# A change to a kernel

A Trainium2 kernel in raw Bass. Each change is traced through the code before it is run; then its result is given, and at the end why.

## The inputs

From the reference program:

~~~python
kernel_name = 'mk_dlrm_tower_d1_rec_r8_85b2f7'
~~~

The reference program's inputs, by name, type and shape:

~~~text
r_dense_features: float32 [512, 128]
ids: int32 [512, 26]
tbl_0: float32 [1250, 128]
tbl_1: float32 [1250, 128]
tbl_2: float32 [125000, 128]
tbl_3: float32 [1000, 128]
tbl_4: float32 [1250, 128]
tbl_5: float32 [12500, 128]
tbl_6: float32 [1000, 128]
tbl_7: float32 [1250, 128]
tbl_8: float32 [12500, 128]
tbl_9: float32 [12500, 128]
tbl_10: float32 [1250, 128]
tbl_11: float32 [1250, 128]
tbl_12: float32 [12500, 128]
tbl_13: float32 [1000, 128]
tbl_14: float32 [1250, 128]
tbl_15: float32 [12500, 128]
tbl_16: float32 [1250, 128]
tbl_17: float32 [1000, 128]
tbl_18: float32 [12500, 128]
tbl_19: float32 [1000, 128]
tbl_20: float32 [1250, 128]
tbl_21: float32 [1250, 128]
tbl_22: float32 [12500, 128]
tbl_23: float32 [1250, 128]
tbl_24: float32 [1250, 128]
tbl_25: float32 [1000, 128]
W_top1: float32 [607, 512]
b_top1: float32 [512]
W_top2: float32 [512, 256]
b_top2: float32 [256]
W_top3: float32 [256, 1]
~~~

## The kernel

This version passes the check below.

~~~python
from contextlib import ExitStack
import concourse.bass as bass
from concourse import mybir
F32 = mybir.dt.float32
I32 = mybir.dt.int32
ALU = mybir.AluOpType
ACT = mybir.ActivationFunctionType
P = 128
QUAD = 4
ROWS = P // QUAD
def interaction_tower(nc, x_T, ids, tables, w_pairs, w_dense, b1, w2, b2, w3, out):
    D, B = x_T.shape
    _, TILES, F = ids.shape
    H1, H2 = w2.shape[1] * P, w2.shape[2]
    KT = w_pairs.shape[1]
    M1, M2 = H1 // P, H2 // P
    GROUPS = [list(range(a, min(a + 4, F))) for a in range(0, F, 4)]
    NG = len(GROUPS)
    QS = P // QUAD
    UNITS = 2
    QU = QS // UNITS
    GBANKS = 3
    NMAX = 256
    MLP = {1: (0, 2 * P), 2: (2 * P, P), 3: (3 * P, P)}
    mlp_nr = {t: n for n, t in enumerate(sorted(MLP))}
    with ExitStack() as ctx:
        def sb(name, shape, dt=F32):
            return ctx.enter_context(nc.sbuf_tensor(name, shape, dt))
        def psum(name, shape):
            return ctx.enter_context(nc.psum_tensor(name, shape, F32))
        def sem(name):
            return ctx.enter_context(nc.semaphore(name))
        ids_sb = sb("ids_sb", [P, TILES, F], I32)
        rows = sb("rows", [P, TILES, F, D])
        feat = sb("feat", [P, B, F + 1])
        prod = sb("prod", [P, KT, B])
        xT = sb("xT", [P, B])
        ident = sb("ident", [P, P])
        wp = sb("wp", [P, KT, H1])
        wd2 = sb("wd2", [P, 2, H1])
        wd = sb("wd", [P, H1])
        w2s = sb("w2s", [P, M1, H2])
        w3s = sb("w3s", [P, M2])
        b1s = sb("b1s", [P, M1])
        b2s = sb("b2s", [P, M2])
        h1 = sb("h1", [P, M1, NMAX])
        h2 = sb("h2", [P, M2, NMAX])
        y = sb("y", [1, B])
        turned = psum("turned", [P, 2, 512])
        gram = psum("gram", [P, GBANKS, 512])
        h1p = psum("h1p", [P, 2, 512])
        h2p = psum("h2p", [P, 512])
        ids_in = sem("ids_in")
        x_in = sem("x_in")
        wd_in = sem("wd_in")
        wp_in = sem("wp_in")
        w2_in = sem("w2_in")
        small_in = sem("small_in")
        gathered = [[sem(f"gathered_{t}_{k}") for k in range(NG)] for t in range(TILES)]
        ident_zero = sem("ident_zero")
        ident_ready = sem("ident_ready")
        pads_zero = sem("pads_zero")
        wd_ready = sem("wd_ready")
        dense_feat = sem("dense_feat")
        turn_done = sem("turn_done")
        feat_ready = sem("feat_ready")
        gram_done = sem("gram_done")
        prod_ready = sem("prod_ready")
        h1_done = sem("h1_done")
        h1_ready = sem("h1_ready")
        h2_done = sem("h2_done")
        h2_ready = sem("h2_ready")
        y_done = sem("y_done")
        y_ready = sem("y_ready")
        y_out = sem("y_out")
        block = ctx.enter_context(nc.Block())
        @block.sync
        def _(sp):
            sp.dma_start(ids_sb[:], ids).then_inc(ids_in, 16)
            sp.dma_start(xT[:], x_T).then_inc(x_in, 16)
            sp.dma_start(wd2[:], w_dense).then_inc(wd_in, 16)
            sp.dma_start(wp[:], w_pairs).then_inc(wp_in, 16)
            sp.dma_start(w2s[:], w2).then_inc(w2_in, 16)
            sp.dma_start(b1s[:], b1).then_inc(small_in, 16)
            sp.dma_start(b2s[:], b2).then_inc(small_in, 16)
            sp.dma_start(w3s[:], w3).then_inc(small_in, 16)
            sp.wait_ge(y_ready, len(MLP))
            sp.dma_start(out, y[:]).then_inc(y_out, 16)
            sp.wait_ge(y_out, 16)
        @block.gpsimd
        def _(pool):
            nc.gpsimd.memset(ident[:], 0.0).then_inc(ident_zero, 1)
            pool.wait_ge(ident_zero, 1)
            nc.gpsimd.affine_select(out=ident[:], in_=ident[:], compare_op=ALU.not_equal, fill=1.0, base=0,
                                    pattern=[[-1, P]], channel_multiplier=1).then_inc(ident_ready, 1)
            pool.wait_ge(ids_in, 16)
            for t in range(TILES):
                for k, group in enumerate(GROUPS):
                    for f in group:
                        pool.indirect_dma_start(
                            out=rows[:, t, f, :], out_offset=None, in_=tables[f],
                            in_offset=bass.IndirectOffsetOnAxis(ap=ids_sb[:, t, f:f + 1], axis=0),
                        ).then_inc(gathered[t][k], 16)
        @block.tensor
        def _(pe):
            def turn(t, k):
                n = t * NG + k
                pe.wait_ge(gathered[t][k], 16 * len(GROUPS[k]))
                if n >= 2:
                    pe.wait_ge(feat_ready, n - 1)
                for i, f in enumerate(GROUPS[k]):
                    last = nc.tensor.transpose(turned[:, n % 2, i * P:(i + 1) * P], rows[:, t, f, :], ident[:])
                last.then_inc(turn_done, 1)
            def products(t, u):
                n = t * UNITS + u
                pe.wait_ge(feat_ready, (t + 1) * NG)
                if n >= GBANKS:
                    pe.wait_ge(prod_ready, n - GBANKS + 1)
                for q in range(QU):
                    for j in range(QUAD):
                        s = t * P + j * QS + u * QU + q
                        last = nc.tensor.matmul(gram[j * ROWS:j * ROWS + F, n % GBANKS, q * F:(q + 1) * F],
                                                feat[:, s, 0:F], feat[:, s, 1:F + 1], start=True, stop=True,
                                                tile_position=(0, j * ROWS))
                last.then_inc(gram_done, 1)
            def layer1(t, half):
                n, (s0, N) = mlp_nr[t], MLP[t]
                pe.wait_ge(prod_ready, (t + 1) * UNITS)
                if n:
                    pe.wait_ge(h1_ready, M1 * (n - 1) + 2 * half + 2)
                for m in (2 * half, 2 * half + 1):
                    to = h1p[:, half, (m % 2) * NMAX:(m % 2) * NMAX + N]
                    cols = slice(m * P, (m + 1) * P)
                    nc.tensor.matmul(to, wd[:, cols], xT[:, s0:s0 + N], start=True, stop=False)
                    for k in range(KT):
                        K = ROWS * min(QUAD, F - QUAD * k)
                        last = nc.tensor.matmul(to, wp[0:K, k, cols], prod[0:K, k, s0:s0 + N],
                                                start=False, stop=(k == KT - 1))
                last.then_inc(h1_done, 1)
            def layer2(t):
                n, (s0, N) = mlp_nr[t], MLP[t]
                pe.wait_ge(h1_ready, M1 * (n + 1))
                if n:
                    pe.wait_ge(y_ready, n)
                for m in range(M2):
                    for k in range(M1):
                        last = nc.tensor.matmul(h2p[:, m * NMAX:m * NMAX + N], w2s[:, k, m * P:(m + 1) * P],
                                                h1[:, k, 0:N], start=(k == 0), stop=(k == M1 - 1))
                last.then_inc(h2_done, 1)
            def layer3(t):
                n, (s0, N) = mlp_nr[t], MLP[t]
                pe.wait_ge(h2_ready, n + 1)
                for k in range(M2):
                    last = nc.tensor.matmul(h2p[0:1, 0:N], w3s[:, k:k + 1], h2[:, k, 0:N],
                                            start=(k == 0), stop=(k == M2 - 1))
                last.then_inc(y_done, 1)
            def behind(t, k):
                if k < UNITS:
                    products(t, k)
                elif t in MLP:
                    if k == 2:
                        if mlp_nr[t] == 0:
                            pe.wait_ge(wd_ready, 1)
                            pe.wait_ge(wp_in, 16)
                        layer1(t, 0)
                    elif k == 3:
                        layer1(t, 1)
                    elif k == 4:
                        if mlp_nr[t] == 0:
                            pe.wait_ge(w2_in, 16)
                        layer2(t)
                    elif k == 5:
                        layer3(t)
            pe.wait_ge(ident_ready, 1)
            for t in range(TILES):
                for k in range(NG):
                    turn(t, k)
                    if t == 0 and k == 0:
                        pe.wait_ge(dense_feat, 1)
                    if t:
                        behind(t - 1, k)
            for k in range(NG):
                behind(TILES - 1, k)
        @block.scalar
        def _(act):
            def copy_turned(t, k):
                n, g = t * NG + k, len(GROUPS[k])
                f0 = GROUPS[k][0] + 1
                act.wait_ge(turn_done, n + 1)
                nc.scalar.copy(feat[:, t * P:(t + 1) * P, f0:f0 + g].rearrange("p s f -> p f s"),
                               turned[:, n % 2, 0:g * P].rearrange("p (f s) -> p f s", s=P)).then_inc(feat_ready, 1)
            def relu1(t, half):
                n, (s0, N) = mlp_nr[t], MLP[t]
                act.wait_ge(h1_done, 2 * n + half + 1)
                if n:
                    act.wait_ge(h2_done, n)
                for m in (2 * half, 2 * half + 1):
                    nc.scalar.activation(h1[:, m, 0:N], h1p[:, half, (m % 2) * NMAX:(m % 2) * NMAX + N],
                                         ACT.Relu, bias=b1s[:, m:m + 1]).then_inc(h1_ready, 1)
            def relu2(t):
                n, (s0, N) = mlp_nr[t], MLP[t]
                act.wait_ge(h2_done, n + 1)
                if n:
                    act.wait_ge(y_done, n)
                for m in range(M2):
                    last = nc.scalar.activation(h2[:, m, 0:N], h2p[:, m * NMAX:m * NMAX + N],
                                                ACT.Relu, bias=b2s[:, m:m + 1])
                last.then_inc(h2_ready, 1)
            def copy_y(t):
                n, (s0, N) = mlp_nr[t], MLP[t]
                act.wait_ge(y_done, n + 1)
                nc.scalar.copy(y[:, s0:s0 + N], h2p[0:1, 0:N]).then_inc(y_ready, 1)
            def behind(t, k):
                if t in MLP:
                    if k == 2:
                        relu1(t, 0)
                    elif k == 3:
                        relu1(t, 1)
                    elif k == 4:
                        relu2(t)
                    elif k == 5:
                        copy_y(t)
            act.wait_ge(x_in, 16)
            nc.scalar.copy(feat[:, :, 0], xT[:]).then_inc(dense_feat, 1)
            act.wait_ge(small_in, 48)
            for t in range(TILES):
                for k in range(NG):
                    copy_turned(t, k)
                    if t:
                        behind(t - 1, k)
            for k in range(NG):
                behind(TILES - 1, k)
        @block.vector
        def _(dve):
            nc.vector.memset(prod[:], 0.0).then_inc(pads_zero, 1)
            dve.wait_ge(wd_in, 16)
            nc.vector.tensor_tensor(wd[:], wd2[:, 0, :], wd2[:, 1, :], ALU.add).then_inc(wd_ready, 1)
            dve.wait_ge(pads_zero, 1)
            for t in range(TILES):
                for u in range(UNITS):
                    n = t * UNITS + u
                    dve.wait_ge(gram_done, n + 1)
                    unit = gram[:, n % GBANKS, 0:QU * F].rearrange("p (q g) -> p g q", g=F)
                    for j in range(QUAD):
                        s0 = t * P + j * QS + u * QU
                        for i in range(QUAD):
                            g = len(range(i, F, QUAD))
                            last = nc.vector.tensor_copy(prod[i * ROWS:i * ROWS + F, 0:g, s0:s0 + QU],
                                                         unit[j * ROWS:j * ROWS + F, i:F:QUAD, :])
                    last.then_inc(prod_ready, 1)
_TABLES = [f"tbl_{f}" for f in range(26)]
def kernel(**inputs):
    import numpy as _np
    import concourse.bacc as _bacc
    from concourse import mybir as _mybir
    from concourse.bass_utils import run_bass_kernel_spmd as _run
    x, ids, W1 = inputs["r_dense_features"], inputs["ids"], inputs["W_top1"]
    W2, W3 = inputs["W_top2"], inputs["W_top3"]
    B, D = x.shape
    F = ids.shape[1]
    H1, H2 = W2.shape
    kt = -(-F // 4)
    slot = _np.zeros((P, kt), _np.int64)
    used = _np.zeros((P, kt), bool)
    row = D
    for f in range(F):
        for g in range(f + 1, F + 1):
            at = 32 * ((g - 1) % 4) + f, (g - 1) // 4
            slot[at], used[at] = row, True
            row += 1
    wp = _np.zeros((P, kt, H1), W1.dtype)
    wp[used] = _np.asarray(W1)[slot[used]]
    laid_out = {
        "x_T": _np.asarray(x).T,
        "ids": _np.asarray(ids).reshape(B // P, P, F).transpose(1, 0, 2),
        **{n: inputs[n] for n in _TABLES},
        "w_pairs": wp,
        "w_dense": _np.stack([W1[:D], W1[row:]], axis=1),
        "b1": _np.asarray(inputs["b_top1"]).reshape(H1 // P, P).T,
        "w2": _np.asarray(W2).reshape(H1 // P, P, H2).transpose(1, 0, 2),
        "b2": _np.asarray(inputs["b_top2"]).reshape(H2 // P, P).T,
        "w3": _np.asarray(W3).reshape(H2 // P, P).T,
    }
    nc = _bacc.Bacc("TRN2", target_bir_lowering=False, num_devices=1)
    arrays, aps = {}, {}
    for name, a in laid_out.items():
        a = _np.ascontiguousarray(a)
        arrays[f"in_{name}"] = a
        aps[name] = nc.dram_tensor(f"in_{name}", a.shape, _mybir.dt.from_np(a.dtype), kind="ExternalInput").ap()
    out = nc.dram_tensor("out", (1, B), F32, kind="ExternalOutput").ap()
    interaction_tower(nc, aps["x_T"], aps["ids"], [aps[n] for n in _TABLES], aps["w_pairs"], aps["w_dense"],
                      aps["b1"], aps["w2"], aps["b2"], aps["w3"], out)
    r = _run(nc, [arrays], core_ids=[0])
    return r.results[0]["out"].reshape(B, 1)
~~~

## The check

Each version is built for the chip and then run in the instruction-level simulator with its race detector on. The run must end, and the outputs must be finite and agree with the reference within bounds. A version can fail by a data race, a semaphore race, a deadlock, NaN or inf, wrong values, a read of memory that it has not written, or a refusal by the build. The simulator fills memory that was never written with NaN and refuses most reads of bytes that still belong to an earlier tile.

## Change 1, to the kernel above

~~~diff
--- before.py
+++ after.py
@@ -2,27 +2,46 @@
 import concourse.bass as bass
 from concourse import mybir
 F32 = mybir.dt.float32
+BF16 = mybir.dt.bfloat16
 I32 = mybir.dt.int32
 ALU = mybir.AluOpType
 ACT = mybir.ActivationFunctionType
 P = 128
 QUAD = 4
 ROWS = P // QUAD
-def interaction_tower(nc, x_T, ids, tables, w_pairs, w_dense, b1, w2, b2, w3, out):
+PARTS = 3
+def interaction_tower(nc, x_T, ids, ids_looked, looked, gathered, w_pairs, w_dense, b1, w2, b2, w3, out):
     D, B = x_T.shape
-    _, TILES, F = ids.shape
+    _, TILES, NGATH = ids.shape
+    NLOOK = len(looked)
+    F = NLOOK + NGATH
     H1, H2 = w2.shape[1] * P, w2.shape[2]
     KT = w_pairs.shape[1]
     M1, M2 = H1 // P, H2 // P
-    GROUPS = [list(range(a, min(a + 4, F))) for a in range(0, F, 4)]
+    LAST = TILES - 1
+    GROUPS = [g for k in range(KT) if (g := [f for f in range(QUAD * k + 1, min(QUAD * k + QUAD, F) + 1) if f > NLOOK])]
     NG = len(GROUPS)
     QS = P // QUAD
     UNITS = 2
     QU = QS // UNITS
     GBANKS = 3
-    NMAX = 256
+    NMAX = 2 * P
+    EARLY_KT = KT - 2
+    EARLY = QUAD * EARLY_KT
+    LATE = F - EARLY
+    CH = looked[0].shape[0] // 125
+    LP = looked[0].shape[0] // CH
     MLP = {1: (0, 2 * P), 2: (2 * P, P), 3: (3 * P, P)}
     mlp_nr = {t: n for n, t in enumerate(sorted(MLP))}
+    LOOK_AFTER = {1: 0, 2: 1, 4: 2, 5: 3}
+    passes = []
+    for t in range(TILES):
+        for k in range(NG):
+            passes.append(("turn", t, k))
+            if t == 0 and k in LOOK_AFTER:
+                passes.append(("look", 0, LOOK_AFTER[k]))
+    pass_nr = {what: n for n, what in enumerate(passes)}
+    assert sum(w == "look" for w, _, _ in passes) == NLOOK
     with ExitStack() as ctx:
         def sb(name, shape, dt=F32):
             return ctx.enter_context(nc.sbuf_tensor(name, shape, dt))
@@ -30,15 +49,21 @@
             return ctx.enter_context(nc.psum_tensor(name, shape, F32))
         def sem(name):
             return ctx.enter_context(nc.semaphore(name))
-        ids_sb = sb("ids_sb", [P, TILES, F], I32)
-        rows = sb("rows", [P, TILES, F, D])
-        feat = sb("feat", [P, B, F + 1])
+        ids_sb = sb("ids_sb", [P, TILES, NGATH], I32)
+        rows = sb("rows", [P, TILES, NGATH, D])
+        feat = sb("feat", [P, TILES, QS, QUAD, ROWS])
         prod = sb("prod", [P, KT, B])
         xT = sb("xT", [P, B])
         ident = sb("ident", [P, P])
+        idl = sb("idl", [P, NLOOK, B], I32)
+        rownr = sb("rownr", [P, CH], I32)
+        onehot = sb("onehot", [P, 2, CH, B], BF16)
+        tab = sb("tab", [P, 2, CH, D])
+        rest1 = sb("rest1", [P, 2, CH, D])
+        rest2 = sb("rest2", [P, 2, CH, D], BF16)
         wp = sb("wp", [P, KT, H1])
         wd2 = sb("wd2", [P, 2, H1])
-        wd = sb("wd", [P, H1])
+        wd = wd2[:, 0, :]
         w2s = sb("w2s", [P, M1, H2])
         w3s = sb("w3s", [P, M2])
         b1s = sb("b1s", [P, M1])
@@ -51,21 +76,29 @@
         h1p = psum("h1p", [P, 2, 512])
         h2p = psum("h2p", [P, 512])
         ids_in = sem("ids_in")
+        idl_in = sem("idl_in")
+        tab_in = [sem(f"tab_in_{e}") for e in range(NLOOK)]
         x_in = sem("x_in")
         wd_in = sem("wd_in")
         wp_in = sem("wp_in")
         w2_in = sem("w2_in")
         small_in = sem("small_in")
-        gathered = [[sem(f"gathered_{t}_{k}") for k in range(NG)] for t in range(TILES)]
+        rows_in = [[sem(f"rows_in_{t}_{k}") for k in range(NG)] for t in range(TILES)]
         ident_zero = sem("ident_zero")
         ident_ready = sem("ident_ready")
+        rownr_ready = sem("rownr_ready")
         pads_zero = sem("pads_zero")
+        feat_pad = sem("feat_pad")
         wd_ready = sem("wd_ready")
         dense_feat = sem("dense_feat")
+        onehot_ready = sem("onehot_ready")
+        rest1_ready = sem("rest1_ready")
+        rest2_ready = sem("rest2_ready")
         turn_done = sem("turn_done")
         feat_ready = sem("feat_ready")
         gram_done = sem("gram_done")
         prod_ready = sem("prod_ready")
+        prod_ready_act = sem("prod_ready_act")
         h1_done = sem("h1_done")
         h1_ready = sem("h1_ready")
         h2_done = sem("h2_done")
@@ -73,23 +106,34 @@
         y_done = sem("y_done")
         y_ready = sem("y_ready")
         y_out = sem("y_out")
+        def upper(words):
+            return words.bitcast(BF16).rearrange("p c (d h) -> p c d h", h=2)[:, :, :, 1]
         block = ctx.enter_context(nc.Block())
         @block.sync
         def _(sp):
             sp.dma_start(ids_sb[:], ids).then_inc(ids_in, 16)
+            sp.dma_start(idl[:], ids_looked.rearrange("(o e) s -> o e s", o=1).to_broadcast([P, NLOOK, B])).then_inc(idl_in, 16)
+            def load_table(e):
+                sp.dma_start(tab[0:LP, e % 2], looked[e].rearrange("(p c) d -> p c d", c=CH)).then_inc(tab_in[e], 16)
+            load_table(0)
             sp.dma_start(xT[:], x_T).then_inc(x_in, 16)
+            load_table(1)
             sp.dma_start(wd2[:], w_dense).then_inc(wd_in, 16)
             sp.dma_start(wp[:], w_pairs).then_inc(wp_in, 16)
             sp.dma_start(w2s[:], w2).then_inc(w2_in, 16)
             sp.dma_start(b1s[:], b1).then_inc(small_in, 16)
             sp.dma_start(b2s[:], b2).then_inc(small_in, 16)
             sp.dma_start(w3s[:], w3).then_inc(small_in, 16)
+            for e in range(2, NLOOK):
+                sp.wait_ge(turn_done, pass_nr["look", 0, e - 2] + 1)
+                load_table(e)
             sp.wait_ge(y_ready, len(MLP))
             sp.dma_start(out, y[:]).then_inc(y_out, 16)
             sp.wait_ge(y_out, 16)
         @block.gpsimd
         def _(pool):
             nc.gpsimd.memset(ident[:], 0.0).then_inc(ident_zero, 1)
+            nc.gpsimd.iota(rownr[:], pattern=[[1, CH]], base=0, channel_multiplier=CH).then_inc(rownr_ready, 1)
             pool.wait_ge(ident_zero, 1)
             nc.gpsimd.affine_select(out=ident[:], in_=ident[:], compare_op=ALU.not_equal, fill=1.0, base=0,
                                     pattern=[[-1, P]], channel_multiplier=1).then_inc(ident_ready, 1)
@@ -97,53 +141,87 @@
             for t in range(TILES):
                 for k, group in enumerate(GROUPS):
                     for f in group:
+                        g = f - NLOOK - 1
                         pool.indirect_dma_start(
-                            out=rows[:, t, f, :], out_offset=None, in_=tables[f],
-                            in_offset=bass.IndirectOffsetOnAxis(ap=ids_sb[:, t, f:f + 1], axis=0),
-                        ).then_inc(gathered[t][k], 16)
+                            out=rows[:, t, g, :], out_offset=None, in_=gathered[g],
+                            in_offset=bass.IndirectOffsetOnAxis(ap=ids_sb[:, t, g:g + 1], axis=0),
+                        ).then_inc(rows_in[t][k], 16)
         @block.tensor
         def _(pe):
-            def turn(t, k):
-                n = t * NG + k
-                pe.wait_ge(gathered[t][k], 16 * len(GROUPS[k]))
+            def bank_free(n):
                 if n >= 2:
                     pe.wait_ge(feat_ready, n - 1)
+            def turn(t, k):
+                n = pass_nr["turn", t, k]
+                pe.wait_ge(rows_in[t][k], 16 * len(GROUPS[k]))
+                bank_free(n)
                 for i, f in enumerate(GROUPS[k]):
-                    last = nc.tensor.transpose(turned[:, n % 2, i * P:(i + 1) * P], rows[:, t, f, :], ident[:])
+                    last = nc.tensor.transpose(turned[:, n % 2, i * P:(i + 1) * P], rows[:, t, f - NLOOK - 1, :],
+                                               ident[:])
                 last.then_inc(turn_done, 1)
-            def products(t, u):
-                n = t * UNITS + u
-                pe.wait_ge(feat_ready, (t + 1) * NG)
+            def look(e):
+                n = pass_nr["look", 0, e]
+                bank_free(n)
+                parts = [upper(tab[0:LP, e % 2]), upper(rest1[0:LP, e % 2]), rest2[0:LP, e % 2]]
+                pe.wait_ge(tab_in[e], 16)
+                pe.wait_ge(onehot_ready, e + 1)
+                for i, part in enumerate(parts):
+                    if i:
+                        pe.wait_ge((rest1_ready, rest2_ready)[i - 1], e + 1)
+                    for c in range(CH):
+                        last = nc.tensor.matmul(turned[:, n % 2, :], part[:, c, :], onehot[0:LP, e % 2, c, :],
+                                                start=(i == 0 and c == 0), stop=(i == PARTS - 1 and c == CH - 1))
+                last.then_inc(turn_done, 1)
+            def gram_bank(n):
                 if n >= GBANKS:
                     pe.wait_ge(prod_ready, n - GBANKS + 1)
+                return n % GBANKS
+            def products(t, u, places):
+                n = t * UNITS + u
+                pe.wait_ge(feat_ready, pass_nr["turn", t, [k for k in range(NG) if GROUPS[k][0] <= places][-1]] + 1)
+                bank = gram_bank(n)
                 for q in range(QU):
                     for j in range(QUAD):
-                        s = t * P + j * QS + u * QU + q
-                        last = nc.tensor.matmul(gram[j * ROWS:j * ROWS + F, n % GBANKS, q * F:(q + 1) * F],
-                                                feat[:, s, 0:F], feat[:, s, 1:F + 1], start=True, stop=True,
-                                                tile_position=(0, j * ROWS))
+                        sample = feat[:, t, u * QU + q, j, :]
+                        last = nc.tensor.matmul(gram[j * ROWS:j * ROWS + places, bank, q * places:(q + 1) * places],
+                                                sample[:, 0:places], sample[:, 1:places + 1],
+                                                start=True, stop=True, tile_position=(0, j * ROWS))
                 last.then_inc(gram_done, 1)
-            def layer1(t, half):
-                n, (s0, N) = mlp_nr[t], MLP[t]
-                pe.wait_ge(prod_ready, (t + 1) * UNITS)
-                if n:
+            def late_products(u):
+                n = TILES * UNITS + u
+                pe.wait_ge(feat_ready, len(passes))
+                pe.wait_ge(feat_pad, 1)
+                bank = gram_bank(n)
+                for q in range(QU):
+                    four = feat[:, LAST, u * QU + q, :, :]
+                    last = nc.tensor.matmul(gram[:, bank, q * QUAD * LATE:(q + 1) * QUAD * LATE],
+                                            four.rearrange("p j f -> p (j f)"), four[:, :, EARLY + 1:F + 1],
+                                            start=True, stop=True)
+                last.then_inc(gram_done, 1)
+            def layer1(t, half, ktiles, dense, stop):
+                n, (s0, N) = mlp_nr[t], MLP[t]
+                if n and dense:
                     pe.wait_ge(h1_ready, M1 * (n - 1) + 2 * half + 2)
                 for m in (2 * half, 2 * half + 1):
                     to = h1p[:, half, (m % 2) * NMAX:(m % 2) * NMAX + N]
                     cols = slice(m * P, (m + 1) * P)
-                    nc.tensor.matmul(to, wd[:, cols], xT[:, s0:s0 + N], start=True, stop=False)
-                    for k in range(KT):
+                    if dense:
+                        last = nc.tensor.matmul(to, wd[:, cols], xT[:, s0:s0 + N], start=(m % 2 == 0), stop=False,
+                                                skip_group_check=True)
+                    for k in ktiles:
                         K = ROWS * min(QUAD, F - QUAD * k)
-                        last = nc.tensor.matmul(to, wp[0:K, k, cols], prod[0:K, k, s0:s0 + N],
-                                                start=False, stop=(k == KT - 1))
-                last.then_inc(h1_done, 1)
+                        last = nc.tensor.matmul(to, wp[0:K, k, cols], prod[0:K, k, s0:s0 + N], start=False,
+                                                stop=(stop and k == ktiles[-1]), skip_group_check=True)
+                if stop:
+                    last.then_inc(h1_done, 1)
             def layer2(t):
                 n, (s0, N) = mlp_nr[t], MLP[t]
-                pe.wait_ge(h1_ready, M1 * (n + 1))
                 if n:
                     pe.wait_ge(y_ready, n)
                 for m in range(M2):
                     for k in range(M1):
+                        if m == 0:
+                            pe.wait_ge(h1_ready, M1 * n + k + 1)
                         last = nc.tensor.matmul(h2p[:, m * NMAX:m * NMAX + N], w2s[:, k, m * P:(m + 1) * P],
                                                 h1[:, k, 0:N], start=(k == 0), stop=(k == M1 - 1))
                 last.then_inc(h2_done, 1)
@@ -156,39 +234,74 @@
                 last.then_inc(y_done, 1)
             def behind(t, k):
                 if k < UNITS:
-                    products(t, k)
-                elif t in MLP:
-                    if k == 2:
-                        if mlp_nr[t] == 0:
-                            pe.wait_ge(wd_ready, 1)
-                            pe.wait_ge(wp_in, 16)
-                        layer1(t, 0)
-                    elif k == 3:
-                        layer1(t, 1)
-                    elif k == 4:
-                        if mlp_nr[t] == 0:
-                            pe.wait_ge(w2_in, 16)
-                        layer2(t)
-                    elif k == 5:
-                        layer3(t)
+                    products(t, k, F)
+                elif t in MLP and k in (2, 3):
+                    if mlp_nr[t] == 0 and k == 2:
+                        pe.wait_ge(wd_ready, 1)
+                        pe.wait_ge(wp_in, 16)
+                    pe.wait_ge(prod_ready, (t + 1) * UNITS)
+                    layer1(t, k - 2, range(KT), True, True)
+                elif t in MLP and k == 4:
+                    if mlp_nr[t] == 0:
+                        pe.wait_ge(w2_in, 16)
+                    layer2(t)
+                elif t in MLP and k == 5:
+                    layer3(t)
             pe.wait_ge(ident_ready, 1)
-            for t in range(TILES):
-                for k in range(NG):
-                    turn(t, k)
-                    if t == 0 and k == 0:
-                        pe.wait_ge(dense_feat, 1)
-                    if t:
-                        behind(t - 1, k)
-            for k in range(NG):
-                behind(TILES - 1, k)
+            for what, t, k in passes:
+                if what == "look":
+                    look(k)
+                    continue
+                turn(t, k)
+                if t == 1 and k == 0:
+                    pe.wait_ge(dense_feat, 1)
+                if t == LAST and k == NG - 1:
+                    continue
+                if t:
+                    behind(t - 1, k)
+                if t == LAST and GROUPS[k][-1] == EARLY:
+                    for later in range(k + 1, NG):
+                        behind(t - 1, later)
+                    for u in range(UNITS):
+                        products(LAST, u, EARLY)
+                    pe.wait_ge(prod_ready, TILES * UNITS)
+                    for half in range(2):
+                        layer1(LAST, half, range(EARLY_KT), True, False)
+            for u in range(UNITS):
+                late_products(u)
+            pe.wait_ge(prod_ready, (TILES + 1) * UNITS)
+            pe.wait_ge(prod_ready_act, UNITS)
+            for half in range(2):
+                layer1(LAST, half, range(EARLY_KT, KT), False, True)
+            layer2(LAST)
+            layer3(LAST)
+        def copy_late(copy, u, quadrants, done):
+            bank = (TILES * UNITS + u) % GBANKS
+            for j in quadrants:
+                s0 = LAST * P + j * QS + u * QU
+                unit = gram[:, bank, 0:QU * QUAD * LATE].rearrange("p (q j g) -> p j g q", j=QUAD, g=LATE)
+                for i in range(min(QUAD, LATE)):
+                    g = len(range(i, LATE, QUAD))
+                    last = copy(prod[i * ROWS:i * ROWS + F, EARLY_KT:EARLY_KT + g, s0:s0 + QU],
+                                unit[j * ROWS:j * ROWS + F, j, i:LATE:QUAD, :])
+            last.then_inc(done, 1)
+        def place(f):
+            return feat[:, :, :, :, f].rearrange("p t q j -> p t j q")
+        def by_quadrant(columns):
+            return columns.rearrange("p (t j q) -> p t j q", j=QUAD, q=QS)
         @block.scalar
         def _(act):
             def copy_turned(t, k):
-                n, g = t * NG + k, len(GROUPS[k])
-                f0 = GROUPS[k][0] + 1
+                n, g = pass_nr["turn", t, k], len(GROUPS[k])
+                f0 = GROUPS[k][0]
                 act.wait_ge(turn_done, n + 1)
-                nc.scalar.copy(feat[:, t * P:(t + 1) * P, f0:f0 + g].rearrange("p s f -> p f s"),
-                               turned[:, n % 2, 0:g * P].rearrange("p (f s) -> p f s", s=P)).then_inc(feat_ready, 1)
+                nc.scalar.copy(feat[:, t, :, :, f0:f0 + g].rearrange("p q j f -> p f j q"),
+                               turned[:, n % 2, 0:g * P].rearrange("p (f j q) -> p f j q", j=QUAD, q=QS)
+                               ).then_inc(feat_ready, 1)
+            def copy_looked(e):
+                n = pass_nr["look", 0, e]
+                act.wait_ge(turn_done, n + 1)
+                nc.scalar.copy(place(e + 1), by_quadrant(turned[:, n % 2, 0:B])).then_inc(feat_ready, 1)
             def relu1(t, half):
                 n, (s0, N) = mlp_nr[t], MLP[t]
                 act.wait_ge(h1_done, 2 * n + half + 1)
@@ -211,69 +324,103 @@
                 act.wait_ge(y_done, n + 1)
                 nc.scalar.copy(y[:, s0:s0 + N], h2p[0:1, 0:N]).then_inc(y_ready, 1)
             def behind(t, k):
-                if t in MLP:
-                    if k == 2:
-                        relu1(t, 0)
-                    elif k == 3:
-                        relu1(t, 1)
-                    elif k == 4:
-                        relu2(t)
-                    elif k == 5:
-                        copy_y(t)
+                if t in MLP and k in (2, 3):
+                    relu1(t, k - 2)
+                elif t in MLP and k == 4:
+                    relu2(t)
+                elif t in MLP and k == 5:
+                    copy_y(t)
             act.wait_ge(x_in, 16)
-            nc.scalar.copy(feat[:, :, 0], xT[:]).then_inc(dense_feat, 1)
+            nc.scalar.copy(place(0), by_quadrant(xT[:])).then_inc(dense_feat, 1)
             act.wait_ge(small_in, 48)
-            for t in range(TILES):
-                for k in range(NG):
-                    copy_turned(t, k)
-                    if t:
-                        behind(t - 1, k)
-            for k in range(NG):
-                behind(TILES - 1, k)
+            for what, t, k in passes:
+                if what == "look":
+                    copy_looked(k)
+                    continue
+                copy_turned(t, k)
+                if t == LAST and k == NG - 1:
+                    continue
+                if t:
+                    behind(t - 1, k)
+                if t == LAST and GROUPS[k][-1] == EARLY:
+                    for later in range(k + 1, NG):
+                        behind(t - 1, later)
+            for u in range(UNITS):
+                act.wait_ge(gram_done, TILES * UNITS + u + 1)
+                copy_late(nc.scalar.copy, u, (3,), prod_ready_act)
+            for half in range(2):
+                relu1(LAST, half)
+            relu2(LAST)
+            copy_y(LAST)
         @block.vector
         def _(dve):
-            nc.vector.memset(prod[:], 0.0).then_inc(pads_zero, 1)
+            def build_onehot(e):
+                if e >= 2:
+                    dve.wait_ge(turn_done, pass_nr["look", 0, e - 2] + 1)
+                for c in range(CH):
+                    last = nc.vector.tensor_tensor(onehot[0:LP, e % 2, c, :], idl[0:LP, e, :],
+                                                   rownr[0:LP, c:c + 1].to_broadcast([LP, B]), ALU.is_equal)
+                last.then_inc(onehot_ready, 1)
+            def split_table(e):
+                dve.wait_ge(tab_in[e], 16)
+                whole, rest = tab[0:LP, e % 2], rest1[0:LP, e % 2]
+                nc.vector.tensor_tensor(rest, whole, upper(whole), ALU.subtract).then_inc(rest1_ready, 1)
+                dve.wait_ge(rest1_ready, e + 1)
+                nc.vector.tensor_tensor(rest2[0:LP, e % 2], rest, upper(rest), ALU.subtract).then_inc(rest2_ready, 1)
+            dve.wait_ge(idl_in, 16)
+            dve.wait_ge(rownr_ready, 1)
+            for e in range(NLOOK):
+                build_onehot(e)
+                split_table(e)
+                if e == 1:
+                    nc.vector.memset(prod[:], 0.0).then_inc(pads_zero, 1)
+                    nc.vector.memset(feat[:, LAST, :, :, F + 1:ROWS], 0.0).then_inc(feat_pad, 1)
             dve.wait_ge(wd_in, 16)
-            nc.vector.tensor_tensor(wd[:], wd2[:, 0, :], wd2[:, 1, :], ALU.add).then_inc(wd_ready, 1)
+            nc.vector.tensor_tensor(wd, wd, wd2[:, 1, :], ALU.add).then_inc(wd_ready, 1)
             dve.wait_ge(pads_zero, 1)
             for t in range(TILES):
+                places = F if t < LAST else EARLY
                 for u in range(UNITS):
                     n = t * UNITS + u
                     dve.wait_ge(gram_done, n + 1)
-                    unit = gram[:, n % GBANKS, 0:QU * F].rearrange("p (q g) -> p g q", g=F)
+                    unit = gram[:, n % GBANKS, 0:QU * places].rearrange("p (q g) -> p g q", g=places)
                     for j in range(QUAD):
                         s0 = t * P + j * QS + u * QU
                         for i in range(QUAD):
-                            g = len(range(i, F, QUAD))
-                            last = nc.vector.tensor_copy(prod[i * ROWS:i * ROWS + F, 0:g, s0:s0 + QU],
-                                                         unit[j * ROWS:j * ROWS + F, i:F:QUAD, :])
+                            g = len(range(i, places, QUAD))
+                            last = nc.vector.tensor_copy(prod[i * ROWS:i * ROWS + places, 0:g, s0:s0 + QU],
+                                                         unit[j * ROWS:j * ROWS + places, i:places:QUAD, :])
                     last.then_inc(prod_ready, 1)
-_TABLES = [f"tbl_{f}" for f in range(26)]
+            for u in range(UNITS):
+                dve.wait_ge(gram_done, TILES * UNITS + u + 1)
+                copy_late(nc.vector.tensor_copy, u, range(3), prod_ready)
+_LOOKED = [3, 6, 13, 17]
+_PLACES = _LOOKED + [f for f in range(26) if f not in _LOOKED]
 def kernel(**inputs):
     import numpy as _np
     import concourse.bacc as _bacc
     from concourse import mybir as _mybir
     from concourse.bass_utils import run_bass_kernel_spmd as _run
-    x, ids, W1 = inputs["r_dense_features"], inputs["ids"], inputs["W_top1"]
+    x, ids, W1 = (_np.asarray(inputs[n]) for n in ("r_dense_features", "ids", "W_top1"))
     W2, W3 = inputs["W_top2"], inputs["W_top3"]
     B, D = x.shape
     F = ids.shape[1]
+    NL = len(_LOOKED)
     H1, H2 = W2.shape
-    kt = -(-F // 4)
-    slot = _np.zeros((P, kt), _np.int64)
-    used = _np.zeros((P, kt), bool)
-    row = D
-    for f in range(F):
-        for g in range(f + 1, F + 1):
-            at = 32 * ((g - 1) % 4) + f, (g - 1) // 4
-            slot[at], used[at] = row, True
+    place = {0: 0, **{f + 1: p + 1 for p, f in enumerate(_PLACES)}}
+    at, row = [], D
+    for a in range(F):
+        for b in range(a + 1, F + 1):
+            f, g = sorted((place[a], place[b]))
+            at.append((32 * ((g - 1) % 4) + f, (g - 1) // 4))
             row += 1
-    wp = _np.zeros((P, kt, H1), W1.dtype)
-    wp[used] = _np.asarray(W1)[slot[used]]
+    wp = _np.zeros((P, -(-F // 4), H1), W1.dtype)
+    wp[tuple(_np.array(at).T)] = W1[D:row]
     laid_out = {
-        "x_T": _np.asarray(x).T,
-        "ids": _np.asarray(ids).reshape(B // P, P, F).transpose(1, 0, 2),
-        **{n: inputs[n] for n in _TABLES},
+        "x_T": x.T,
+        "ids": ids[:, _PLACES[NL:]].reshape(B // P, P, F - NL).transpose(1, 0, 2),
+        "ids_looked": ids[:, _LOOKED].T,
+        **{f"tbl_{f}": inputs[f"tbl_{f}"] for f in range(F)},
         "w_pairs": wp,
         "w_dense": _np.stack([W1[:D], W1[row:]], axis=1),
         "b1": _np.asarray(inputs["b_top1"]).reshape(H1 // P, P).T,
@@ -288,7 +435,8 @@
         arrays[f"in_{name}"] = a
         aps[name] = nc.dram_tensor(f"in_{name}", a.shape, _mybir.dt.from_np(a.dtype), kind="ExternalInput").ap()
     out = nc.dram_tensor("out", (1, B), F32, kind="ExternalOutput").ap()
-    interaction_tower(nc, aps["x_T"], aps["ids"], [aps[n] for n in _TABLES], aps["w_pairs"], aps["w_dense"],
-                      aps["b1"], aps["w2"], aps["b2"], aps["w3"], out)
+    tables = [aps[f"tbl_{f}"] for f in _PLACES]
+    interaction_tower(nc, aps["x_T"], aps["ids"], aps["ids_looked"], tables[:NL], tables[NL:], aps["w_pairs"],
+                      aps["w_dense"], aps["b1"], aps["w2"], aps["b2"], aps["w3"], out)
     r = _run(nc, [arrays], core_ids=[0])
     return r.results[0]["out"].reshape(B, 1)
~~~

### Trace

1. Hunks in order.
   - Constants: BF16, `PARTS`. The signature splits the tables into `looked` and `gathered`; `NLOOK`=4, `NGATH`=22, F=26, `GROUPS` filtered, `EARLY`/`LATE`, `LOOK_AFTER`, `passes`.
   - SBUF: `feat` becomes [P,4,32,4,32]; `idl`, `rownr`, `onehot`, `tab`, `rest1`, `rest2` are added; `wd` aliases `wd2[:, 0, :]`.
   - Semaphores: `tab_in`, `rows_in`, `onehot_ready`, `rest1_ready`, `rest2_ready`, `feat_pad`, `prod_ready_act` and others.
   - Sync: `idl` broadcast, table loads. Pool: `iota`, gathers re-indexed.
   - PE: `look`, new `products`, `late_products`, split `layer1`, finer `layer2` waits, loop over `passes`.
   - ACT: `copy_looked`, new `feat` layout, late copies. DVE: one-hot, table split, pads, early and late copies.
   - Host: places permuted, weights re-slotted.

2. Shapes. KT=7, so `EARLY_KT`=5, `EARLY`=20, `LATE`=6. `GROUPS` drops 1..4 and leaves 5-8, 9-12, 13-16, 17-20, 21-24, 25-26, so NG=6. `g = f - NLOOK - 1` runs 0..21, inside 22 columns. `GROUPS[k][-1] == EARLY` holds at k=3.

3. Pass numbers, by hand for t=0: turn0=0, turn1=1, look0=2, turn2=3, look1=4, turn3=5, turn4=6, look2=7, turn5=8, look3=9. Then turn(1,0)=10, turn(1,1)=11, up to turn(3,5)=27. There are four looks, so the assert holds; `len(passes)`=28.

4. Do the `turned` banks stay guarded? `bank_free` waits `feat_ready >= n - 1`, and ACT adds one per pass in pass order. Pass n-2 is the (n-1)th increment. For n=2 the wait is 1, for n=10 it is 9. The earlier tenant of each bank has been copied out, so this closes.

5. Do the double-buffered table tiles race? For e=2, sync waits `turn_done >= pass_nr["look",0,0]+1` = 3, and so does `build_onehot(2)`. `look(0)` itself waits `tab_in[0]`, `onehot_ready`, `rest1_ready` and `rest2_ready`, so its completion follows DVE's last reads of `tab` slot 0 and `rest1` slot 0. DVE's own read of `rest1` waits `rest1_ready >= e + 1`. Closed for `tab`, `onehot`, `rest1` and `rest2`.

6. Values of a look. `rownr[p,c]` = p*CH+c matches `"(p c) d -> p c d"`. `upper` takes the high half of each fp32 word, and two subtractions leave three bf16 parts, multiplied by a one-hot. One accumulation group covers 512 columns, one PSUM bank. Nothing is lost here. CH depends on the table's row count.

7. `feat` layout. Sample t*128+j*32+q goes to `feat[:, t, q, j, :]`; `by_quadrant` splits as (t j q), and `products` reads `feat[:, t, u * QU + q, j, :]`. These agree. `copy_looked(e)` writes place e+1 for all four t, so place 4 of tile 0 is written only by `copy_looked(3)`.

8. Who orders `products` after these copies? The wait is `pe.wait_ge(feat_ready, pass_nr["turn", t, [k ... if GROUPS[k][0] <= places][-1]] + 1)`. With places=26 the last such k is 5.
   - t=0: `pass_nr["turn",0,5]` = 8, so the wait is `feat_ready >= 9`.
   - The ninth increment comes from `copy_turned(0,5)`. `copy_looked(3)` is pass 9 and makes `feat_ready` 10.
   The threshold therefore does not cover the last look. Can another wait on PE supply it?

9. PE's order around that point: turn(0,5), look(3), turn(1,0), `pe.wait_ge(dense_feat, 1)`, `behind(0, 0)` = `products(0, 0, F)`.
   - turn(1,0), n=10: `bank_free` waits `feat_ready >= 9`, not 10. Its `rows_in[1][0]` wait concerns the gather alone.
   - `dense_feat` is raised by ACT's first copy, long before `copy_looked(3)`.
   - `gram_bank(0)`: n=0 < 3, no wait.
   PE issuing look(3) earlier says nothing of ACT's later copy of its result. The Trainium skill's architecture page states that engines run in parallel and synchronize only through semaphores. So `products(0,0)` reads `feat[:, 0, 0:16, :, 0:27]`, place 4 included, with nothing ordering it after ACT's write of place 4.

10. Neighbours of that place. `products(0,1)` follows turn(1,1), n=11, whose `bank_free` waits 10, so that one is covered. For t=1, 2 and 3 the waits exceed 10. The EARLY call on t=3 picks k=3, and all its inputs were copied by then. The gap is confined to unit 0 of tile 0, places 4 as stationary column and as moving column.

11. Late path. `late_products` waits 28 passes and `feat_pad`. Units n=8 and 9 use banks 2 and 0 after `prod_ready` 6 and 7. `copy_late` gives quadrant 3 to ACT and 0..2 to DVE in one bank; the skill's PSUM page says different quadrants of a bank may be accessed together. The late copies write `prod` k-tiles 5 and 6, while the early `layer1` reads 0..4. PE waits both `prod_ready` 10 and `prod_ready_act` 2 before the remainder. No gap here.

12. `layer1` flags: `start=(m % 2 == 0)` clears the bank once; the odd m finds its bits clear and overwrites, which is the skill's idiom for two groups in one bank. The early call on LAST comes after `behind(2, 2..5)` and waits `h1_ready` 6 and 8, so the old bank contents are consumed. `layer2`'s wait per k reaches M1*n+4 before m=1.

13. Weighing. On the printed lines the table buffers, PSUM banks and late path close. One access stays open: PE's read of place 4 of tile 0 in `products(0,0)` against ACT's `copy_looked(3)`, because the threshold is 9 where 10 is needed. The missing edge exists on every schedule, although a late gather for tile 1 may hide it in the values. If the read came early it would also see unwritten bytes, but the unordered pair itself is the first-ranked fault. The forecast is a data race on `feat`.

Verdict before the run: it fails with a data race (chance of passing: 5 in 100).

### Result

The version read memory that it had not written, or went out of bounds.

~~~text
RuntimeError: Attempt to read data for sbuf tensor feat (id: 8) accessed memory that's partially uninitialized
~~~

## Trying a fix

Step 9 found this: the unwritten bytes of `feat` are place 4, read by `products(0, 0)` at `feat_ready` 9. PE must wait for 10. Separately, `k == NG - 1` skips only k=5, so k=4 repeats `behind(2, 4)` on PE and ACT; both guards must skip groups above `EARLY`.

~~~diff
--- before.py
+++ after.py
@@ -256,5 +256,6 @@
                 if t == 1 and k == 0:
                     pe.wait_ge(dense_feat, 1)
-                if t == LAST and k == NG - 1:
+                    pe.wait_ge(feat_ready, pass_nr["look", 0, NLOOK - 1] + 1)
+                if t == LAST and GROUPS[k][0] > EARLY:
                     continue
                 if t:
@@ -339,5 +340,5 @@
                     continue
                 copy_turned(t, k)
-                if t == LAST and k == NG - 1:
+                if t == LAST and GROUPS[k][0] > EARLY:
                     continue
                 if t:
~~~

The tenth `feat_ready` follows `copy_looked(3)`, so every place of tile 0 is written before its first product. That copy needs only the already issued `look(3)`, so no cycle arises. Skipping k=4 and k=5 leaves one `layer2` and one `relu2` per MLP entry, and `h2_done` ends at 3 as the waits count. A fault in the late path, hidden so far, is the remaining risk. Chance of passing: 85 in 100.

The patched version passed the check.

The run confirms the two edits together; neither was run alone, and the patched version was not run on a chip. The wait cures the early read: `products(0, 0)` needs that copy, so no overlap it could safely keep is lost. The guards drop only repeated work, and no part of the change is given up. The threshold inside `products`, or a `LOOK_AFTER` that places the last look before `turn(0, 5)`, would cover place 4 as well; the guards would still be needed.

## Why change 1 failed

The deciding rule is in the code: some wait that the reading engine passes before the read must reach the increment of the last needed writer, of whichever kind. `products(0, 1)` has the same threshold of 9 and is held by the bank wait of `turn(1, 1)`. Before the change, every copy that raised `feat_ready` was of a turn, and `(t + 1) * NG` counted them all.

For the second fault the rule is that, among increments of 1, one which a wait is not meant to count must be ordered after that wait or after the increments that it is meant to count. The repeat's increment of `h2_done` comes before that of `layer2(LAST)`, which `relu2(LAST)` counts as the third. Before the change each `behind(t, k)` was called once per engine.

A chip that read place 4 that early would multiply stale SBUF bytes; this was not run on a chip.

The trace in hindsight. Steps 8 and 9 found the pair and the counts correctly. Step 13 chose the wrong consequence: "the unordered pair itself is the first-ranked fault". It assumed a race report would precede the memory check. The bytes of place 4 have one writer, `copy_looked(3)`, so a read that overtakes it meets never-written bytes, which the check refuses.

Step 12 also missed the second fault, the repeated `behind(2, 4)`. The repeat lifts `h2_done` and `h2_ready` to 3, so `relu2(LAST)`, waiting for 3, can pass before `layer2(LAST)` finishes. Step 13's "One access stays open" is therefore false as well, and so is its claim that the PSUM banks and the late path close: `relu2(LAST)` can read `h2p` while `layer2(LAST)` writes it. Running the loop through k=4 would have shown it. The failing run stopped before showing any effect of this, and the patched version mends both faults, so that effect was never run.

To carry over. When a change adds a second kind of producer to a counted semaphore, check each consumer's threshold, together with the waits its engine has already passed, against the last producer it needs of either kind. If those bytes have only that one writer, expect the uninitialized-read check when a matmul that consumes them, like those of `products`, runs early.
